# A change to a kernel

A Trainium2 kernel in raw Bass. Each change is traced through the code before it is run; then its result is given, and at the end why.

## The inputs

From the reference program:

~~~python
kernel_name = 'mk_flamingo_gated_d4_seqx_r4_42fd64'
~~~

The reference program's inputs, by name, type and shape:

~~~text
x: float32 [2, 1024, 256]
ctx_768: float32 [2, 77, 192]
mask_BxS2_bk0: bool [2, 77]
g_xattn: float32 [4]
g_ffn: float32 [4]
L0_xattn_ln1_g: float32 [256]
L0_xattn_ln1_b: float32 [256]
L0_xattn_ln2_g: float32 [192]
L0_xattn_ln2_b: float32 [192]
L0_xattn_Wq: float32 [256, 256]
L0_xattn_bq: float32 [256]
L0_xattn_Wk: float32 [192, 256]
L0_xattn_bk: float32 [256]
L0_xattn_Wv: float32 [192, 256]
L0_xattn_bv: float32 [256]
L0_xattn_Wo: float32 [256, 256]
L0_xattn_bo: float32 [256]
L0_ffn_gate_w: float32 [8, 256]
L0_ffn_gate_bias: float32 [8]
L0_ffn_Wu: float32 [8, 1024, 256]
L0_ffn_bu: float32 [8, 1024]
L0_ffn_Wd: float32 [8, 256, 1024]
L0_ffn_bd: float32 [8, 256]
L0_ffn_sWu: float32 [1024, 256]
L0_ffn_sbu: float32 [1024]
L0_ffn_sWd: float32 [256, 1024]
L0_ffn_sbd: float32 [256]
L1_xattn_ln_x_g: float32 [192]
L1_xattn_ln_x_b: float32 [192]
L1_xattn_ln_l_g: float32 [256]
L1_xattn_ln_l_b: float32 [256]
L1_xattn_qn_g: float32 [64]
L1_xattn_kn_g: float32 [64]
L1_xattn_Wq: float32 [256, 256]
L1_xattn_Wkv: float32 [512, 192]
L1_xattn_Wlkv: float32 [512, 256]
L1_xattn_Wo: float32 [256, 256]
L1_xattn_bo: float32 [256]
L1_ffn_gate_w: float32 [8, 256]
L1_ffn_gate_b: float32 [8]
L1_ffn_expert_w: float32 [8, 256, 256]
L1_ffn_expert_b: float32 [8, 256]
L2_xattn_Wq: float32 [256, 256]
L2_xattn_bq: float32 [256]
L2_xattn_Wk: float32 [192, 256]
L2_xattn_bk: float32 [256]
L2_xattn_Wv: float32 [192, 256]
L2_xattn_bv: float32 [256]
L2_xattn_Wo: float32 [256, 256]
L2_xattn_bo: float32 [256]
L2_xattn_ln_gamma: float32 [256]
L2_xattn_ln_beta: float32 [256]
L2_ffn_Wg: float32 [256, 1024]
L2_ffn_bg: float32 [1024]
L2_ffn_Wu: float32 [256, 1024]
L2_ffn_bu: float32 [1024]
L2_ffn_Wd: float32 [1024, 256]
L2_ffn_bd: float32 [256]
L2_ffn_Wq: float32 [256, 512]
L2_ffn_keys: float32 [4, 64, 2, 64]
L2_ffn_down_embed: float32 [1024, 256]
L2_ffn_up_embed: float32 [1024, 256]
L3_xattn_Wq: float32 [256, 512]
L3_xattn_Wk: float32 [192, 512]
L3_xattn_Wv: float32 [192, 512]
L3_xattn_Wo: float32 [512, 256]
L3_xattn_bo: float32 [256]
L3_ffn_W1: float32 [8, 256, 1024]
L3_ffn_b1: float32 [8, 1024]
L3_ffn_W2: float32 [8, 1024, 256]
L3_ffn_b2: float32 [8, 256]
L3_ffn_Wr: float32 [256, 8]
L3_ffn_br: float32 [8]
~~~

## The kernel

This version passes the check below. Parts that the changes do not touch are left out, as marked.

~~~python
import concourse.bass as bass
from concourse import mybir
from concourse.alu_op_type import AluOpType as ALU
from contextlib import ExitStack
F32 = mybir.dt.float32
F32R = mybir.dt.float32r
U32 = mybir.dt.uint32
U8 = mybir.dt.uint8
ACT = mybir.ActivationFunctionType
X_AXIS = mybir.AxisListType.X
P = 128
B, S, D = 2, 1024, 256
# ... lines 13 to 18 left out
CTOK = CT * P
# ... lines 20 to 25 left out
WB = 1024
# ... lines 27 to 45 left out
        self.it, self.free, self.done, self.over = it, free, None, False
# ... lines 47 to 63 left out
    def __init__(self, kind, phases, tile=0, c=0, b=0, layer=0, key=0, item=0, h=0, name="", gain=None, second=False,
                 big=False, whole=False, final=False):
        self.kind, self.phases, self.tile, self.c, self.b, self.layer, self.key = kind, phases, tile, c, b, layer, key
        self.item, self.h, self.name, self.gain, self.second = item, h, name, gain, second
        self.big, self.whole, self.final = big, whole, final
# ... lines 69 to 71 left out
    def raised(self, name, by=1):
        if name not in self.counts or self.counts[name] >= 2000:
            n = sum(k[0] == name for k in self.sems)
            self.sems[name, n] = self.semaphore(f"{name}_{n}")
            self.sems[name, -1] = self.sems[name, n]
            self.counts[name] = 0
        self.counts[name] += by
        return (self.sems[name, -1], self.counts[name])
class Steps:
    def __init__(self, signals, name):
        self.signals, self.name, self.at = signals, name, None
    def next(self):
        self.at = self.signals.raised(self.name)
        return (self.at[0], 1)
def along(ap, axis, n):
    u = ap.unsqueeze(axis)
    shape = list(u.shape)
    shape[axis] = n
    return u.to_broadcast(shape)
# ... lines 91 to 98 left out
    def small(job, at, offsets=None):
# ... lines 100 to 102 left out
    def weights(name, at, hi_at, whole=False):
        job = Job("weight", 3, name=name, whole=whole)
        return small(job, at, [0, max(0, hi_at - at), max(0, hi_at - at)])
    def experts(layer, b, at, pace=1):
# ... lines 107 to 124 left out
    def tokens(key, c, at, gain=None, second=False):
# ... lines 126 to 200 left out
            e = small(Job("peer", 17, tile=b * TPB + i, key=5, final=i == TPB - 1), s + pace * i)
# ... lines 202 to 223 left out
def build_program(nc, A):
    ctx = ExitStack()
    with ctx:
# ... lines 227 to 239 left out
        raised = signals.raised
        X = sb("X", [P, TILES, D])
        XTh = sb("XT_hi", [P, KD, B * S], F32R)
        XTl = sb("XT_lo", [P, KD, B * S], F32R)
        def split_buffer(name, n):
            at = place[0]
            hi, lo = sb(f"{name}_hi", [P, n], F32R), sb(f"{name}_lo", [P, n], F32R)
            return hi, lo, sb(f"{name}_raw", [P, n], F32, at + 4 * n), at
        def weight_slot(name):
            hi, lo, raw, at = split_buffer(name, WB)
# ... lines 250 to 263 left out
        ONES = sb("ONES", [P, 1024], F32, keys1_at)
        MASK = sb("MASK", [P, 1024], F32, keys1_at + 4096)
        SIM = sb("SIM", [P, 8, 64], F32, keys1_at + 8192)
        GRID = sb("GRID", [P, 2, 256], F32, keys1_at + 10240)
        EXB = sb("EXB", [P, 64 + 256 + 32], F32, keys1_at + 12288)
        RY = sb("RY", [P, 4, 64], F32, keys1_at + 13696)
# ... lines 270 to 288 left out
        iota = sb("iota", [P, 64])
        rank8 = sb("rank8", [P, 8])
# ... lines 291 to 306 left out
        I8f = sb("I8f", [P, 8, 8])
        T8 = sb("T8", [P, 4, 8])
        CA = sb("CA", [P, 4, 8])
        CX = sb("CX", [P, 4, 16])
        pz = sb("pz", [P, 16])
# ... lines 312 to 329 left out
        W, at = {}, {"keys1_region": [], "keys23": [], "scratch": [], "router": [], "ones": []}
# ... lines 331 to 800 left out
        def plan_mlp(j, p):
            if p < 2:
# ... lines 803 to 816 left out
                j.w.hold.until(j.up[-1])
# ... lines 818 to 820 left out
            j.left = [raised("mlp_down_done") for _ in range(2)]
            for h in j.hs:
                h.until(j.left[1])
            j.wd.hold.until(j.left[1])
# ... lines 825 to 834 left out
        def plan_keys(j, p):
            j.old = at["scratch"] + at["keys1_region"]
            j.loaded = raised("keys_load", 16)
            at["keys"] = j.loaded
        def plan_peer(j, p):
            c = j.tile // CT
            if p == 0:
# ... lines 842 to 844 left out
                j.w.hold.until(j.q_done)
# ... lines 846 to 853 left out
                j.ps3.until(j.sim_at)
            elif p == 3:
                pass
            elif p == 4:
                j.grid = raised("grid_picked")
            elif p == 5:
                j.shifted, j.exp = raised("scores_shifted"), raised("score_exp")
# ... lines 861 to 884 stand in the diff
                        at["keys1_region"] = [j.dense]
            elif p == 14:
                j.wd = [W["pd_0"], W["pd_1"]]
                j.pd, j.pd_done, j.silu = [], [], []
                for i in range(2):
                    j.pd.append(small_banks.take())
                    j.pd_done.append(raised("peer_down_done"))
                    j.silu.append(raised("peer_silu"))
                    j.pd[i].until(j.silu[i])
                    j.wd[i].hold.until(j.pd_done[i])
                xt_free[c] = [j.pd_done[1]]
                j.weighted = raised("dense_weighted")
                j.hs.until(j.weighted)
            elif p == 15:
# ... lines 899 to 904 left out
                j.S.until(j.s_turned[1])
            else:
# ... lines 907 to 909 left out
                j.wu.hold.until(j.projected)
# ... lines 911 to 916 left out
        PLAN = {"load": plan_load, "context": plan_context, "context0": plan_context0, "context1": plan_context1,
                "context2": plan_context2, "context3": plan_context3, "weight": plan_weight, "tokens": plan_tokens,
                "attention": plan_attention, "keys1": plan_keys1, "query1": plan_query1, "head1": plan_head1,
                "out1": plan_out1, "router": plan_router, "expert": plan_expert, "linear": plan_linear,
                "mlp": plan_mlp, "keys": plan_keys, "peer": plan_peer, "store": plan_store}
        for j, p in order:
            PLAN[j.kind](j, p)
        def product(e, out, lhs, rhs, first, last):
# ... lines 925 to 928 left out
        def xt(k, lo, hi):
# ... lines 930 to 932 left out
        def tensor(e):
# ... lines 934 to 936 left out
            def wait_weights(job):
                e.wait_ge(*job.hi)
                e.wait_ge(*job.lo)
# ... lines 940 to 942 left out
            def wait_free(hold):
                for t in hold.free:
                    e.wait_ge(*t)
# ... lines 946 to 959 left out
            def project_out(j, w, w0, n):
# ... lines 961 to 964 left out
                hi, lo = j.ot.it
# ... lines 966 to 975 left out
            for j, p in order:
# ... lines 977 to 1077 left out
                elif kind == "attention":
# ... lines 1079 to 1107 left out
                    elif layer == 2:
                        if p in (2, 3):
# ... lines 1110 to 1113 left out
                            for g in (2 * p - 4, 2 * p - 3):
                                wait_free(j.pss[g])
                                lo = 64 * (g % 2)
# ... lines 1117 to 1293 left out
                elif kind == "mlp":
# ... lines 1295 to 1306 left out
                    else:
                        wait_weights(j.wd)
                        d0 = j.item % 2 * 512
                        for f in range(2):
                            e.wait_ge(*j.hi[f])
                            e.wait_ge(*j.lo[f])
# ... lines 1313 to 1323 left out
                elif kind == "peer":
# ... lines 1325 to 1352 left out
                    elif p == 16:
                        e.wait_ge(*j.wu.loaded)
                        wait_free(j.po)
                        for i in range(8):
                            if i % 4 == 0:
                                e.wait_ge(*j.s_at[i // 4])
                            m = e.matmul(j.po.it[:, 0:D], j.ST.it[:, i * P:(i + 1) * P],
                                         j.wu.hold.it[3][:, i * D:(i + 1) * D], start=i == 0, stop=i == 7)
                        m.then_inc(j.projected[0], 1)
        def scalar(e):
            steps = Steps(signals, "scalar_step")
            def wait_free(hold):
                for t in hold.free:
                    e.wait_ge(*t)
            def key_values(j, parts, slot):
# ... lines 1368 to 1370 left out
                e.activation(V1[0:parts, slot, :], j.ps.it[0:parts, D:2 * D], ACT.Copy).then_inc(j.v_at[0], 1)
                wait_free(j.kn)
                e.activation(j.kn.it[0:parts, 0:D], j.ps.it[0:parts, 0:D], ACT.Copy).then_inc(j.raw[0], 1)
                e.activation(j.kn.it[0:parts, D:2 * D], j.ps.it[0:parts, 0:D], ACT.Square).then_inc(j.squared[0], 1)
            def key_columns(j, parts, key0):
                e.wait_ge(*j.turned)
                e.activation(KT1[:, :, key0:key0 + parts],
                             j.ps2.it[:, 0:2 * P].rearrange("p (e k) -> p e k", e=2)[:, :, 0:parts], ACT.Copy,
                             scale=col("kng")).then_inc(j.kt_at[0], 1)
            def out_high(j, n):
                wait_free(j.ot)
                e.activation(j.ot.it[0][:, 0:n * P], j.ops.it[:, 0:n * P], ACT.Copy).then_inc(j.ot_hi[0], 1)
            for j, p in order:
# ... lines 1384 to 1388 left out
                elif kind == "context":
                    if p == 0:
# ... lines 1391 to 1393 left out
                        m.then_inc(j.raw[0], 1)
# ... lines 1395 to 1397 left out
                            for k, n in ((0, P), (1, DC - P)):
                                m = e.activation(dst[0:n, k, :], j.ps2.it[0:n, k * B * KC:(k + 1) * B * KC], ACT.Identity,
                                                 scale=col(scale, k, n), bias=col(bias, k, n))
                        m.then_inc(j.done[0], 1)
                elif kind == "context0":
                    if p == 1:
                        for i in range(2):
# ... lines 1405 to 1410 stand in the diff
                    elif p == 3:
                        key_columns(j, KC, S)
                elif kind == "keys1":
                    if p == 0:
                        key_values(j, P, j.tile % TPB)
                    elif p == 2:
                        key_columns(j, P, j.tile % TPB * P)
                elif kind == "context2":
                    if p == 1:
                        e.wait_ge(*j.added)
                        e.wait_ge(*j.zeroed)
                        vv = j.kv.it[0:KC, D:2 * D].rearrange("p (q two d) -> p q two d", two=2, d=16)
                        for i in range(2):
                            m = e.activation(V2[:, :, i, 16 * i:16 * i + 16], vv[:, :, i, :], ACT.Copy)
# ... lines 1425 to 1429 left out
                elif kind == "context3":
                    if p == 3:
# ... lines 1432 to 1434 left out
                        e.activation(V3[:, :], j.ps2.it[0:KC, :], ACT.Copy).then_inc(j.v_at[0], 1)
                elif kind == "tokens":
                    if p == j.phases - 1:
                        for t in j.old:
                            e.wait_ge(*t)
                        for k in range(KD):
                            hi = XTh[:, k, j.c * CTOK:(j.c + 1) * CTOK]
                            e.wait_ge(*j.turned[k])
                            if j.gain:
# ... lines 1444 to 1447 left out
                                e.activation(hi, j.y[k].it[:, :], ACT.Copy).then_inc(j.hi[k][0], 1)
                            else:
                                e.activation(hi, j.ps[k].it[:, :], ACT.Copy).then_inc(j.hi[k][0], 1)
                elif kind == "attention":
                    layer = j.layer
                    if layer == 0:
                        if p == 0:
                            e.wait_ge(*j.q_done)
                            wait_free(j.qs)
                            e.activation(j.qs.it[:, 0:D], j.ps.it[:, 0:D], ACT.Copy).then_inc(j.q_at[0], 1)
                        elif p == 2:
                            e.wait_ge(*j.top)
                            wait_free(j.pb)
                            e.activation(j.pb.it[:, 0:KC], j.ps3.it[:, 0:KC], ACT.Exp, bias=j.tn.it[:, 20:21],
                                         accum_out=j.tn.it[:, 0:1]).then_inc(j.exp[0], 1)
                        elif p == 4:
                            e.wait_ge(*j.p_turned)
                            wait_free(j.pT)
                            e.activation(j.pT.it[0:KC, 0:P], j.ps4.it[0:KC, 0:P], ACT.Copy).then_inc(j.pT_at[0], 1)
# ... lines 1467 to 1469 left out
                    elif layer == 2:
# ... lines 1471 to 1475 left out
                        elif p == 1:
                            e.wait_ge(*j.turned)
                            wait_free(j.qT)
                            e.activation(j.qT.it[:, 0:D], j.ps2.it[:, 0:D], ACT.Copy).then_inc(j.qT_at[0], 1)
                        elif p in (2, 3):
# ... lines 1481 to 1483 left out
                            for g in (2 * p - 4, 2 * p - 3):
                                e.wait_ge(*j.scored[g])
                                e.activation(j.pb.it[:, g * 4 * KC:(g + 1) * 4 * KC], j.pss[g].it[:, 0:4 * KC], ACT.Exp,
                                             scale=j.tn.it[:, 17:18]).then_inc(j.exp[g][0], 1)
                        elif p in (5, 6):
# ... lines 1489 to 1491 left out
                            e.activation(j.pT[g].it[0:KC, :], j.ps4[g].it[0:KC, :], ACT.Copy).then_inc(j.pT_at[g][0], 1)
# ... lines 1493 to 1495 left out
                    else:
                        if p == 0:
                            e.wait_ge(*j.q_done)
                            wait_free(j.qs)
                            e.activation(j.qs.it[:, :], j.ps.it[:, :], ACT.Copy).then_inc(j.q_at[0], 1)
                        elif p == 1:
                            e.wait_ge(*j.turned)
                            wait_free(j.qT)
                            e.activation(j.qT.it[:, :], j.ps2.it[:, :], ACT.Copy, scale=0.125).then_inc(j.qT_at[0], 1)
                        elif p == 2:
                            e.wait_ge(*j.shifted[1])
                            e.activation(j.pb.it[:, 0:8 * KC], j.pb.it[:, 0:8 * KC], ACT.Exp).then_inc(j.exp[0], 1)
                        elif p == 4:
                            e.wait_ge(*j.p_turned[0])
                            wait_free(j.pT[0])
                            e.activation(j.pT[0].it[0:KC, :], j.ps4[0].it[0:KC, :], ACT.Copy).then_inc(j.pT_at[0][0], 1)
# ... lines 1512 to 1514 left out
                elif kind == "query1":
                    if p == 0:
                        e.wait_ge(*j.q_done)
                        wait_free(j.qn)
                        e.activation(j.qn.it[:, 0:D], j.ps.it[:, 0:D], ACT.Copy).then_inc(j.raw[0], 1)
                        e.activation(j.qn.it[:, D:2 * D], j.ps.it[:, 0:D], ACT.Square).then_inc(j.squared[0], 1)
                elif kind == "head1":
                    if p == 0:
                        e.wait_ge(*j.top)
                        wait_free(j.pb)
                        for n in range(2):
                            e.activation(j.pb.it[:, n * 512:(n + 1) * 512], j.ps[n].it[:, :], ACT.Exp, bias=j.tn.it[:, 3:4],
                                         accum_out=j.tn.it[:, 4 + n:5 + n]).then_inc(j.exp[n][0], 1)
                        e.wait_ge(*j.q.sc_at)
                        e.activation(j.pb.it[:, S:S + KC], j.q.sc.it[:, j.h * KC:(j.h + 1) * KC], ACT.Exp, bias=j.tn.it[:, 3:4],
                                     accum_out=j.tn.it[:, 6:7]).then_inc(j.exp[2][0], 1)
                    elif p == 2:
                        for n in (0, 2):
# ... lines 1533 to 1536 left out
                            e.activation(j.pT[n].it[0:kp, 0:w], j.ps4[n].it[0:kp, 0:w], ACT.Copy).then_inc(j.pT_at[n][0], 1)
# ... lines 1538 to 1541 left out
                elif kind == "router":
                    if p == 0:
                        if j.layer == 0:
                            e.wait_ge(*j.logits)
                            e.activation(sm[:, 1, :], sm[:, 0, :], ACT.Tanh, scale=0.5).then_inc(j.exp[0], 1)
                        else:
                            e.wait_ge(*j.shifted)
                            e.activation(sm[:, 1, :], sm[:, 3, :], ACT.Exp).then_inc(j.exp[0], 1)
                    elif p == 2:
# ... lines 1551 to 1554 left out
                        e.activation(j.rwT.it[r0:r0 + ne, :], j.ps2.it[0:ne, :], ACT.Copy).then_inc(j.rwT_at[0], 1)
                elif kind == "expert":
                    if p < 8:
                        bias = col("bu0" if j.layer == 0 else "b13", j.item * 8 + p)
                        hh, hl, raw = j.hs[p].it
                        e.wait_ge(*j.up[p])
                        wait_free(j.hs[p])
                        e.activation(raw[:, :], j.ups[p].it[:, :], ACT.Gelu, bias=bias).then_inc(j.gelu[p][0], 1)
                        e.wait_ge(*j.gelu[p])
                        e.activation(hh[:, :], raw[:, :], ACT.Copy).then_inc(j.hi[p][0], 1)
                elif kind == "mlp":
                    if p < 2:
                        hh, hl, raw = j.hs[p].it
                        e.wait_ge(*j.up[2 * p])
                        wait_free(j.hs[p])
                        e.activation(raw[:, :], j.ps[2 * p].it[:, :], ACT.Silu,
                                     bias=col("bg2", j.item * 2 + p)).then_inc(j.silu[p][0], 1)
                        e.wait_ge(*j.prod[p])
                        e.activation(hh[:, :], raw[:, :], ACT.Copy).then_inc(j.hi[p][0], 1)
                elif kind == "peer":
                    if p == 0:
                        e.wait_ge(*j.q_done)
                        wait_free(j.qs)
                        e.activation(j.qs.it[:, :], j.ps.it[:, :], ACT.Copy).then_inc(j.q_at[0], 1)
                    elif p == 1:
                        e.wait_ge(*j.turned)
                        wait_free(j.qT)
                        e.activation(j.qT.it[:, :], j.ps2.it[:, :], ACT.Copy).then_inc(j.qT_at[0], 1)
                    elif p == 2:
                        e.wait_ge(*j.scored)
                        for t in j.scratch:
                            e.wait_ge(*t)
                        e.activation(SIM[:, :, :].rearrange("p a k -> p (a k)"), j.ps3.it[:, :], ACT.Copy).then_inc(j.sim_at[0], 1)
                    elif p == 5:
                        e.wait_ge(*j.shifted)
# ... lines 1590 to 1596 stand in the diff
                    elif p == 15:
                        wait_free(j.ST)
                        for i in range(2):
                            e.wait_ge(*j.s_turned[i])
                            e.activation(j.ST.it[:, i * 512:(i + 1) * 512], j.ps4[i].it[:, :], ACT.Copy).then_inc(j.s_at[i][0], 1)
        def vector(e):
            steps = Steps(signals, "vector_step")
            def wait_free(hold):
                for t in hold.free:
                    e.wait_ge(*t)
            def statistics(src, ln, n, parts, eps):
# ... lines 1608 to 1614 left out
                e.tensor_scalar(rs[0:parts, 0:n], mv[0:parts, 0:n, 1], LN_EPS, None, ALU.add).then_inc(eps[0], 1)
            def normalise(src, dst, ln, n, parts, normal):
                st6, mv, rs = ln
                for i in range(n):
                    m = e.tensor_scalar(dst(i), src(i), mv[0:parts, i, 0:1], rs[0:parts, i:i + 1], ALU.subtract, ALU.mult)
                m.then_inc(normal[0], 1)
            def head_norms(j, sq, parts, tn):
                e.wait_ge(*j.pow)
                e.tensor_scalar(tn[0:parts, 0:4], tn[0:parts, 0:4], 0.125, 1e-8, ALU.mult, ALU.max).then_inc(*steps.next())
                e.wait_ge(*steps.at)
                e.reciprocal(tn[0:parts, 4:8], tn[0:parts, 0:4]).then_inc(*steps.next())
                e.wait_ge(*steps.at)
                e.wait_ge(*j.raw)
                q3 = sq[0:parts, 0:D].rearrange("p (h d) -> p h d", d=64)
                e.tensor_tensor(q3, q3,
                                along(tn[0:parts, 4:8], 2, 64), ALU.mult).then_inc(j.normal[0], 1)
            def head_sums(j, sq, parts, tn):
                e.wait_ge(*j.squared)
                wait_free(j.tn)
                e.tensor_reduce(tn[0:parts, 0:4], sq[0:parts, D:2 * D].rearrange("p (h d) -> p h d", d=64), X_AXIS,
                                ALU.add).then_inc(j.summed[0], 1)
            def inverse_norm(j, tn, parts, factor):
# ... lines 1637 to 1639 left out
                return e.reciprocal(tn[0:parts, 1:2], tn[0:parts, 0:1])
            def out_low(j, n):
                e.wait_ge(*j.ot_hi)
                hi, lo = j.ot.it
                e.tensor_tensor(lo[:, 0:n * P], j.ops.it[:, 0:n * P], hi[:, 0:n * P].bitcast(F32),
                                ALU.subtract).then_inc(j.ot_lo[0], 1)
            def residual(j, layer):
                e.wait_ge(*j.projected)
                e.wait_ge(*j.row_added)
                e.scalar_tensor_tensor(X[:, j.tile, :], j.po.it[:, 0:D], tg[:, layer:layer + 1], X[:, j.tile, :],
                                       ALU.mult, ALU.add).then_inc(j.x_added[0], 1)
            def normal_p(j, pb, n, sums):
                tn = j.tn.it
                e.wait_ge(*j.exp[-1] if n == 16 else j.exp)
                p3 = pb[:, 0:n * KC].rearrange("p (h k) -> p h k", k=KC)
                e.tensor_reduce(tn[:, 0:n], p3, X_AXIS, ALU.add).then_inc(*steps.next())
                e.wait_ge(*steps.at)
                e.reciprocal(tn[:, 28:28 + n], tn[:, 0:n]).then_inc(*steps.next())
                e.wait_ge(*steps.at)
                e.tensor_tensor(p3, p3, along(tn[:, 28:28 + n], 2, KC), ALU.mult).then_inc(j.normal[0], 1)
            for j, p in order:
                kind, b = j.kind, j.b
                if kind == "load":
                    if p == 1:
# ... lines 1664 to 1670 left out
                        e.tensor_scalar(maskn[:, :, :], maskf[:, :, :], -1.0, FLT_MAX, ALU.add, ALU.mult).then_inc(*steps.next())
# ... lines 1672 to 1685 left out
                elif kind == "context0":
                    if p == 2:
                        e.wait_ge(*j.row)
                        for i in range(2):
                            e.wait_ge(*j.v_done[i])
                            e.tensor_tensor(V0[:, i, :], j.pv[i].it[0:KC, 0:D], j.r.it[0:KC, 0:D],
                                            ALU.add).then_inc(j.v_at[i][0], 1)
# ... lines 1693 to 1728 left out
                elif kind == "weight":
                    if p == 2 and not j.whole:
                        hi, lo, raw = j.hold.it[0:3]
                        e.wait_ge(*j.hi)
                        e.tensor_tensor(lo[:, :], raw[:, :], hi[:, :].bitcast(F32), ALU.subtract).then_inc(j.lo[0], 1)
                elif kind == "tokens":
# ... lines 1735 to 1751 left out
                    else:
                        for k in range(KD):
                            hi, lo = (x[:, k, j.c * CTOK:(j.c + 1) * CTOK] for x in (XTh, XTl))
# ... lines 1755 to 1842 left out
                elif kind == "query1":
# ... lines 1844 to 1852 left out
                    else:
                        bb = j.tile // TPB
                        s3 = j.sc.it[:, :].rearrange("p (h k) -> p h k", k=KC)
# ... lines 1856 to 1889 left out
                elif kind == "router":
# ... lines 1891 to 1914 left out
                    elif p == 1:
# ... lines 1916 to 1945 left out
                        if j.layer == 0:
                            e.tensor_tensor(lf[4][:, 0:CT], L[2][:, :, 0], L[2][:, :, 1], ALU.add).then_inc(*steps.next())
                            e.wait_ge(*steps.at)
                            e.tensor_scalar(lf[4][:, 0:CT], lf[4][:, 0:CT], 1e-6, None, ALU.add).then_inc(*steps.next())
# ... lines 1950 to 1953 left out
                        e.tensor_scalar(RW[:, j.c, :, 0:ne], L[1], gate, None, ALU.mult).then_inc(j.rw[0], 1)
                    elif p == 3:
                        for i in range(2):
# ... lines 1957 to 1961 left out
                            e.tensor_tensor(x2, x2, j.ps3[i].it[:, :], ALU.add).then_inc(j.x_added[i][0], 1)
                elif kind == "expert":
                    if p < 8:
                        hh, hl, raw = j.hs[p].it
                        e.wait_ge(*j.hi[p])
                        e.tensor_tensor(hl[:, :], raw[:, :], hh[:, :].bitcast(F32), ALU.subtract).then_inc(j.lo[p][0], 1)
                    elif p == 15:
                        e.wait_ge(*j.rw)
                        for i, t in enumerate(tiles_of(j.c)):
# ... lines 1971 to 1973 left out
                            e.scalar_tensor_tensor(X[:, t, :], acc[i // 2][:, i % 2 * D:(i % 2 + 1) * D],
                                                   RW[:, j.c, i, j.item:j.item + 1], X[:, t, :], ALU.mult,
                                                   ALU.add).then_inc(j.x_added[i][0], 1)
                elif kind == "linear":
# ... lines 1978 to 1981 left out
                    e.scalar_tensor_tensor(X[:, t, :], j.ps[p].it[:, 0:D], RW[:, j.c, p, 2 * j.item:2 * j.item + 1], X[:, t, :],
                                           ALU.mult, ALU.add).then_inc(j.x_half[p][0], 1)
                    e.wait_ge(*j.x_half[p])
                    e.scalar_tensor_tensor(X[:, t, :], j.ps[p].it[:, D:2 * D], RW[:, j.c, p, 2 * j.item + 1:2 * j.item + 2],
                                           X[:, t, :], ALU.mult, ALU.add).then_inc(j.x_added[p][0], 1)
                elif kind == "mlp":
                    if p < 2:
                        hh, hl, raw = j.hs[p].it
                        e.wait_ge(*j.silu[p])
                        e.wait_ge(*j.up[2 * p + 1])
                        e.scalar_tensor_tensor(raw[:, :], j.ps[2 * p + 1].it[:, :], col("bu2", j.item * 2 + p), raw[:, :],
                                               ALU.add, ALU.mult).then_inc(j.prod[p][0], 1)
                        e.wait_ge(*j.hi[p])
                        e.tensor_tensor(hl[:, :], raw[:, :], hh[:, :].bitcast(F32), ALU.subtract).then_inc(j.lo[p][0], 1)
                    else:
                        for i, t in enumerate(tiles_of(j.c)):
# ... lines 1998 to 2000 left out
                            e.scalar_tensor_tensor(X[:, t, :], acc[i // 2][:, i % 2 * D:(i % 2 + 1) * D], tg[:, 6:7], X[:, t, :],
                                                   ALU.mult, ALU.add).then_inc(j.x_added[i][0], 1)
                elif kind == "peer":
                    g4 = GRID[:, 0, :].rearrange("p (h a b) -> p h a b", a=8, b=8)
                    gh = [GRID[:, i, :].rearrange("p (h c) -> p h c", h=4) for i in range(2)]
                    sel = GRID[:, 1, :]
                    if p == 3:
# ... lines 2008 to 2015 left out
                        for h in range(4):
                            e.tensor_tensor(g4[:, h, :, :], along(V8[:, h, :], 2, 8), along(V8[:, 4 + h, :], 1, 8), ALU.add)
                        e.wait_ge(*steps.at)
                        e.tensor_copy(I8f[:, :, :], I8[:, :, :]).then_inc(*steps.next())
                    elif p == 4:
                        e.wait_ge(*steps.at)
                        for h in range(4):
                            m = e.max(T8[:, h, :], gh[0][:, h, :])
                        m.then_inc(*steps.next())
                        e.wait_ge(*steps.at)
                        for h in range(4):
                            m = e.match_replace(gh[1][:, h, :], T8[:, h, :], gh[0][:, h, :], -FLT_MAX)
                        m.then_inc(*steps.next())
                        e.wait_ge(*steps.at)
                        e.tensor_tensor(sel, sel, GRID[:, 0, :], ALU.not_equal).then_inc(*steps.next())
                        e.wait_ge(*steps.at)
                        e.tensor_reduce(CA[:, :, :].rearrange("p h a -> p (h a)"), sel.rearrange("p (h b) -> p h b", b=8),
                                        X_AXIS, ALU.add).then_inc(j.grid[0], 1)
                    elif p == 5:
                        e.tensor_tensor(EXB[:, 0:64].rearrange("p (h k) -> p h k", h=4), SIM[:, 0:4, 0:16],
                                        along(V8[:, 0:4, 0], 2, 16), ALU.subtract)
                        e.tensor_tensor(EXB[:, 64:320].rearrange("p (h k) -> p h k", h=4), SIM[:, 4:8, :],
                                        along(V8[:, 4:8, 0], 2, 64), ALU.subtract)
                        e.tensor_tensor(EXB[:, 320:352].rearrange("p (h k) -> p h k", h=4), T8[:, :, :], along(T8[:, :, 0], 2, 8),
                                        ALU.subtract)
                        e.tensor_tensor(gh[0], gh[0], along(T8[:, :, 0], 2, 64), ALU.subtract).then_inc(j.shifted[0], 1)
                    elif p == 6:
                        oh = ONES[:, 0:512].rearrange("p (h x a) -> p h x a", h=4, x=16)
                        e.wait_ge(*j.grid)
                        for h in range(4):
                            m = e.tensor_tensor(oh[:, h], along(iota[:, 0:16], 2, 8), along(I8f[:, h, :], 1, 16), ALU.is_equal)
                        m.then_inc(*steps.next())
                        e.wait_ge(*steps.at)
                        for h in range(4):
                            m = e.tensor_tensor(oh[:, h], oh[:, h], along(CA[:, h, :], 1, 16), ALU.mult)
                        m.then_inc(*steps.next())
                        e.wait_ge(*steps.at)
                        e.tensor_reduce(CX[:, :, :].rearrange("p h x -> p (h x)"), ONES[:, 0:512].rearrange("p (h a) -> p h a", a=8),
                                        X_AXIS, ALU.add).then_inc(*steps.next())
# ... lines 2055 to 2110 stand in the diff
                        e.wait_ge(*j.dense)
                        e.tensor_tensor(j.S.it[:, 0:1024], j.S.it[:, 0:1024], j.hs.it[:, 0:1024], ALU.mult).then_inc(j.weighted[0], 1)
                    elif p == 16:
                        e.wait_ge(*j.projected)
                        e.wait_ge(*j.x_old)
                        e.scalar_tensor_tensor(X[:, j.tile, :], j.po.it[:, 0:D], tg[:, 6:7], X[:, j.tile, :], ALU.mult,
                                               ALU.add).then_inc(j.x_added[0], 1)
        def gpsimd(e):
            def wait_free(hold):
                for t in hold.free:
                    e.wait_ge(*t)
            def root(rs, power, done):
                e.tensor_tensor(rs, rs, power, ALU.pow).then_inc(done[0], 1)
            def add_row(j, layer):
                e.wait_ge(*j.x_old)
                e.wait_ge(*j.x_seen)
                e.tensor_tensor(X[:, j.tile, :], X[:, j.tile, :], row(f"bo{layer}"), ALU.add).then_inc(j.row_added[0], 1)
            for j, p in order:
# ... lines 2129 to 2144 left out
                        parts = P if kind == "keys1" else KC
                        e.wait_ge(*j.summed)
                        root(j.tn.it[0:parts, 0:4], half[0:parts, 4:8], j.pow)
                elif kind == "context2":
                    if p == 0:
                        for t in j.region:
                            e.wait_ge(*t)
                        e.memset(V2[:, :, :, :], 0.0).then_inc(j.zeroed[0], 1)
# ... lines 2153 to 2163 stand in the diff
                        root(j.ln.it[2][:, 0:CT], half[:, 0:CT], j.pow)
                    elif p == 1 and j.second:
                        e.wait_ge(*j.eps2)
                        root(j.ln.it[2][:, 0:CT], half[:, 0:CT], j.pow2)
                elif kind == "attention":
                    if j.layer == 2:
                        if p == 0:
                            e.wait_ge(*j.squared)
                            root(j.tn.it[:, 16:17], half[:, 4:5], j.pow)
                        elif p == 8:
                            e.wait_ge(*j.z_at)
                            e.tensor_tensor(j.z.it[:, 0:D], j.z.it[:, 0:D], row("bo2"), ALU.add).then_inc(j.z_row[0], 1)
# ... lines 2176 to 2178 left out
                        elif p == 10:
                            e.wait_ge(*j.z_gamma)
                            e.tensor_tensor(j.z.it[:, 0:D], j.z.it[:, 0:D], row("beta2"), ALU.add).then_inc(j.z_beta[0], 1)
# ... lines 2182 to 2184 left out
                            e.tensor_tensor(X[:, j.tile, :], X[:, j.tile, :], j.z.it[:, 0:D], ALU.add).then_inc(j.x_added[0], 1)
# ... lines 2186 to 2190 left out
                        root(j.tn.it[:, 0:4], half[:, 4:8], j.pow)
                elif kind == "out1":
                    if p == 0:
                        add_row(j, 1)
                elif kind == "mlp":
                    if p == 2 and j.rows:
                        for i, t in enumerate(tiles_of(j.c)):
# ... lines 2198 to 2230 stand in the diff
            def wait_free(hold):
                for t in hold.free:
                    e.wait_ge(*t)
            def load_halves(w, name, token):
                w3 = w.it[:, 0:1024].rearrange("p (k n) -> p k n", k=2)
                wait_free(w)
                e.dma_start(w3[:, 0, :], A[name][0:P, :]).then_inc(token[0], 16)
                e.dma_start(w3[0:DC - P, 1, :], A[name][P:DC, :]).then_inc(token[0], 16)
            for j, p in order:
                kind = j.kind
                if kind == "load" and p == 0:
# ... lines 2242 to 2248 left out
                    e.dma_start(iota[:, :], A["iota"]).then_inc(j.const[0], 16)
                    e.dma_start(rank8[:, :], A["rank8"]).then_inc(j.const[0], 16)
# ... lines 2251 to 2255 left out
                elif kind == "weight":
                    if p == 0:
                        wait_free(j.hold)
                        hi, lo, raw, whole, load_name = j.hold.it
                        if j.whole:
                            e.dma_start(whole[:, :], A["up_embed"]).then_inc(j.loaded[0], 16)
                        else:
                            e.dma_start(raw[:, :], A["blocks"][BLOCKS.index(j.name)]).then_inc(j.loaded[0], 16)
                elif kind == "context0" and p == 0:
                    load_halves(j.w, "ctxw0", j.loaded)
                    wait_free(j.r)
                    e.dma_start(j.r.it[0:KC, 0:D], A["ctxrows"][0:1, :].rearrange("a d -> (a d)").partition_broadcast(KC)).then_inc(j.row[0], 16)
                elif kind == "context1" and p == 0:
                    load_halves(j.w, "ctxw1", j.loaded)
                elif kind == "context2" and p == 0:
                    load_halves(j.w, "ctxw2", j.loaded)
# ... lines 2272 to 2278 left out
                elif kind == "keys":
                    for t in j.old:
                        e.wait_ge(*t)
                    e.dma_start(KEYS[:, :, :].rearrange("p j k -> p (j k)"), A["keys"]).then_inc(j.loaded[0], 16)
# ... lines 2283 to 2293 left out
def lay_out(np, inputs):
# ... lines 2295 to 2299 left out
        at = 0
# ... lines 2301 to 2335 left out
        at, n = COLS[name]
# ... lines 2337 to 2359 left out
    return {
# ... lines 2361 to 2364 left out
        "iota": np.tile(np.arange(64, dtype=np.float32), (P, 1)),
        "rank8": np.tile(np.arange(8, dtype=np.float32) - 100, (P, 1)),
# ... lines 2367 to 2391 left out
~~~

## The check

Each version is built for the chip and then run in the instruction-level simulator with its race detector on. The run must end, and the outputs must be finite and agree with the reference within bounds. A version can fail by a data race, a semaphore race, a deadlock, NaN or inf, wrong values, a read of memory that it has not written, or a refusal by the build. The simulator fills memory that was never written with NaN and refuses most reads of bytes that still belong to an earlier tile.

## Change 1, to the kernel above

~~~diff
--- before.py
+++ after.py
@@ -861,24 +861,13 @@
             elif p == 6:
                 pass
             elif p in (7, 8):
-                if p == 7:
-                    j.ones, j.ranked = [], []
-                for _ in range(2):
-                    j.ones.append(raised("ones_made"))
-                    j.ranked.append(raised("ones_ranked"))
+                pass
             elif p == 9:
-                j.ex_at = raised("ex_scaled")
-                j.ry_at = raised("ry_done")
+                j.scaled = raised("ex_scaled")
                 j.S, j.hs = p_ring.take(), p_ring.take()
-                j.outer, j.product, j.added = [raised("outer_done")], [], []
             elif p < 14:
-                h = p - 10
-                j.product.append(raised("dense_product"))
-                if h > 0:
-                    j.added.append(raised("dense_added"))
-                if h < 3:
-                    j.outer.append(raised("outer_done"))
-                else:
+                if p == 13:
+                    j.product = raised("dense_product")
                     j.dense = raised("dense_done")
                     at["scratch"] = [j.dense]
                     if j.final:
@@ -1405,6 +1394,10 @@
                             e.wait_ge(*j.k_done[i])
                             e.activation(kT0[:, i, :, :].rearrange("p b k -> p (b k)"), j.ps[i].it[:, 0:B * KC], ACT.Identity,
                                          bias=col("bk0", i)).then_inc(j.k_at[i][0], 1)
+                elif kind == "weight":
+                    if p == 1 and not j.whole:
+                        e.wait_ge(*j.loaded)
+                        e.activation(j.hold.it[0][:, :], j.hold.it[2][:, :], ACT.Copy).then_inc(j.hi[0], 1)
                 elif kind == "context1":
                     if p == 1:
                         key_values(j, KC, TPB)
@@ -1590,7 +1583,7 @@
                         e.activation(EXB[:, :], EXB[:, :], ACT.Exp)
                         e.activation(GRID[:, 0, :], GRID[:, 0, :], ACT.Exp).then_inc(j.exp[0], 1)
                     elif p == 14:
-                        e.wait_ge(*j.product[3])
+                        e.wait_ge(*j.product)
                         for i in range(2):
                             e.wait_ge(*j.pd_done[i])
                             e.activation(j.hs.it[:, i * 512:(i + 1) * 512], j.pd[i].it[:, :], ACT.Silu).then_inc(j.silu[i][0], 1)
@@ -2055,56 +2048,60 @@
                         e.wait_ge(*steps.at)
                         e.tensor_scalar(CX[:, :, :], CX[:, :, :], -100.0, None, ALU.add).then_inc(*steps.next())
                         e.wait_ge(*steps.at)
-                    elif p in (7, 8, 9):
-                        if p > 7:
-                            e.wait_ge(*j.ranked[2 * p - 15])
-                            m = e.tensor_reduce(RY[:, 2 * p - 16:2 * p - 14, :].rearrange("p h y -> p (h y)"),
-                                                ONES[:, :].rearrange("p (c b) -> p c b", b=8), X_AXIS, ALU.add)
-                            m.then_inc(*(steps.next() if p == 8 else (j.ry_at[0], 1)))
-                            if p == 8:
-                                e.wait_ge(*steps.at)
-                        if p < 9:
-                            for i in range(2):
-                                h = 2 * p - 14 + i
-                                oy = ONES[:, i * 512:(i + 1) * 512].rearrange("p (y b) -> p y b", b=8)
-                                e.tensor_tensor(oy, along(iota[:, 0:64], 2, 8), along(I8f[:, 4 + h, :], 1, 64),
-                                                ALU.is_equal).then_inc(j.ones[h][0], 1)
-                        else:
-                            e.wait_ge(*j.exp)
-                            e.tensor_reduce(pz[:, 0:4], EXB[:, 320:352].rearrange("p (h k) -> p h k", h=4), X_AXIS,
-                                            ALU.add).then_inc(*steps.next())
-                            e.tensor_tensor(GRID[:, 0, :], GRID[:, 0, :], sel, ALU.mult)
-                            e.wait_ge(*steps.at)
-                            e.reciprocal(pz[:, 4:8], pz[:, 0:4]).then_inc(*steps.next())
-                            e.wait_ge(*steps.at)
-                            ex = EXB[:, 0:64].rearrange("p (h k) -> p h k", h=4)
-                            e.tensor_tensor(ex, ex, along(pz[:, 4:8], 2, 16), ALU.mult).then_inc(j.ex_at[0], 1)
-                            t8 = T8[:, :, :].rearrange("p h a -> p (h a)")
-                            e.tensor_reduce(t8, GRID[:, 0, :].rearrange("p (h b) -> p h b", b=8), X_AXIS,
-                                            ALU.add).then_inc(*steps.next())
-                            e.wait_ge(*steps.at)
-                            e.scalar_tensor_tensor(t8, I8f[:, 0:4, :].rearrange("p h a -> p (h a)"), 16.0, t8, ALU.is_ge,
-                                                   ALU.mult).then_inc(*steps.next())
-                            e.wait_ge(*steps.at)
-                            e.tensor_tensor(T8[:, :, :], T8[:, :, :], along(pz[:, 4:8], 2, 8), ALU.mult).then_inc(*steps.next())
-                            e.wait_ge(*steps.at)
-                            e.tensor_reduce(pz[:, 8:9], t8, X_AXIS, ALU.add).then_inc(*steps.next())
+                    elif p in (7, 8):
+                        g = p - 7
+                        for i in range(2):
+                            oy = ONES[:, i * 512:(i + 1) * 512].rearrange("p (y b) -> p y b", b=8)
+                            e.tensor_tensor(oy, along(iota[:, 0:64], 2, 8), along(I8f[:, 4 + 2 * g + i, :], 1, 64),
+                                            ALU.is_equal).then_inc(*steps.next())
+                        e.wait_ge(*steps.at)
+                        oy = ONES[:, :].rearrange("p (y b) -> p y b", b=8)
+                        e.tensor_tensor(oy, oy, along(rank8[:, :], 1, 128), ALU.mult).then_inc(*steps.next())
+                        e.wait_ge(*steps.at)
+                        e.tensor_reduce(RY[:, 2 * g:2 * g + 2, :].rearrange("p h y -> p (h y)"), oy, X_AXIS,
+                                        ALU.add).then_inc(*steps.next())
+                        e.wait_ge(*steps.at)
+                    elif p == 9:
+                        e.wait_ge(*j.exp)
+                        e.tensor_reduce(pz[:, 0:4], EXB[:, 320:352].rearrange("p (h k) -> p h k", h=4), X_AXIS,
+                                        ALU.add).then_inc(*steps.next())
+                        e.tensor_tensor(GRID[:, 0, :], GRID[:, 0, :], sel, ALU.mult)
+                        e.wait_ge(*steps.at)
+                        e.reciprocal(pz[:, 4:8], pz[:, 0:4]).then_inc(*steps.next())
+                        t8 = T8[:, :, :].rearrange("p h a -> p (h a)")
+                        e.tensor_reduce(t8, GRID[:, 0, :].rearrange("p (h b) -> p h b", b=8), X_AXIS, ALU.add)
+                        e.wait_ge(*steps.at)
+                        ex = EXB[:, 0:64].rearrange("p (h k) -> p h k", h=4)
+                        e.tensor_tensor(ex, ex, along(pz[:, 4:8], 2, 16), ALU.mult).then_inc(j.scaled[0], 1)
+                        e.wait_ge(*j.scaled)
+                        e.scalar_tensor_tensor(t8, I8f[:, 0:4, :].rearrange("p h a -> p (h a)"), 16.0, t8, ALU.is_ge,
+                                               ALU.mult).then_inc(*steps.next())
+                        e.wait_ge(*steps.at)
+                        e.tensor_tensor(T8[:, :, :], T8[:, :, :], along(pz[:, 4:8], 2, 8), ALU.mult).then_inc(*steps.next())
+                        e.wait_ge(*steps.at)
+                        e.tensor_reduce(pz[:, 8:9], t8, X_AXIS, ALU.add).then_inc(*steps.next())
                     elif p in (10, 11, 12, 13):
                         h = p - 10
                         s3, b3 = (x.it[:, 0:1024].rearrange("p (x y) -> p x y", y=64) for x in (j.S, j.hs))
-                        m3 = (MASK if h % 2 == 0 else ONES)[:, :].rearrange("p (x y) -> p x y", y=64)
+                        m3 = MASK[:, :].rearrange("p (x y) -> p x y", y=64)
+                        ex = EXB[:, 0:64].rearrange("p (h k) -> p h k", h=4)
+                        ey = EXB[:, 64:320].rearrange("p (h k) -> p h k", h=4)
                         if h == 0:
                             e.wait_ge(*steps.at)
-                            e.wait_ge(*j.ry_at)
                             wait_free(j.S)
-                        if h > 2:
-                            e.wait_ge(*j.added[0])
+                            wait_free(j.hs)
+                        e.tensor_tensor(b3, along(ex[:, h, :], 2, 64), along(ey[:, h, :], 1, 16), ALU.mult)
                         e.tensor_tensor(m3, along(CX[:, h, :], 2, 64), along(RY[:, h, :], 1, 16), ALU.is_gt).then_inc(*steps.next())
                         e.wait_ge(*steps.at)
-                        e.wait_ge(*j.outer[h])
-                        e.tensor_tensor(s3 if h == 0 else m3, m3, b3, ALU.mult).then_inc(j.product[h][0], 1)
+                        if h == 0:
+                            e.tensor_tensor(s3, m3, b3, ALU.mult).then_inc(*steps.next())
+                            e.wait_ge(*steps.at)
+                        else:
+                            e.tensor_tensor(m3, m3, b3, ALU.mult).then_inc(*(steps.next() if h < 3 else (j.product[0], 1)))
+                            e.wait_ge(*(steps.at if h < 3 else j.product))
+                            e.tensor_tensor(s3, s3, m3, ALU.add).then_inc(*steps.next())
+                            e.wait_ge(*steps.at)
                         if h == 3:
-                            e.wait_ge(*j.added[2])
                             e.tensor_tensor(j.S.it[:, 1023:1024], j.S.it[:, 1023:1024], pz[:, 8:9], ALU.add).then_inc(j.dense[0], 1)
                     elif p == 14:
                         e.wait_ge(*j.silu[1])
@@ -2153,11 +2150,6 @@
                     elif p == 1:
                         e.wait_ge(*j.squared)
                         root(j.tn.it[0:KC, 0:1], half[0:KC, 4:5], j.pow)
-                elif kind == "weight":
-                    if p == 1 and not j.whole:
-                        hi, lo, raw = j.hold.it[0:3]
-                        e.wait_ge(*j.loaded)
-                        e.tensor_copy(hi[:, :], raw[:, :]).then_inc(j.hi[0], 1)
                 elif kind == "tokens":
                     if p == 0:
                         e.wait_ge(*j.eps)
@@ -2198,33 +2190,6 @@
                             e.wait_ge(*j.x_old[i])
                             e.wait_ge(*j.x_seen[i])
                             e.tensor_tensor(X[:, t, :], X[:, t, :], row("bd2"), ALU.add).then_inc(j.rows[i][0], 1)
-                elif kind == "peer":
-                    if p in (7, 8):
-                        for i in range(2):
-                            h = 2 * p - 14 + i
-                            oy = ONES[:, i * 512:(i + 1) * 512].rearrange("p (y b) -> p y b", b=8)
-                            e.wait_ge(*j.ones[h])
-                            e.tensor_tensor(oy, oy, along(rank8[:, :], 1, 64), ALU.mult).then_inc(j.ranked[h][0], 1)
-                    elif p in (9, 10, 11, 12, 13):
-                        s3, b3 = (x.it[:, 0:1024].rearrange("p (x y) -> p x y", y=64) for x in (j.S, j.hs))
-                        h = p - 9
-                        if p > 10:
-                            m3 = (MASK if (p - 10) % 2 == 0 else ONES)[:, :].rearrange("p (x y) -> p x y", y=64)
-                        if p < 13:
-                            ex = EXB[:, 0:64].rearrange("p (h k) -> p h k", h=4)
-                            ey = EXB[:, 64:320].rearrange("p (h k) -> p h k", h=4)
-                            if h == 0:
-                                e.wait_ge(*j.ex_at)
-                                wait_free(j.hs)
-                            else:
-                                e.wait_ge(*j.product[h - 1])
-                            e.tensor_tensor(b3, along(ex[:, h, :], 2, 64), along(ey[:, h, :], 1, 16),
-                                            ALU.mult).then_inc(j.outer[h][0], 1)
-                        if p > 10:
-                            e.wait_ge(*j.product[p - 10])
-                            if p > 11:
-                                e.wait_ge(*j.added[p - 12])
-                            e.tensor_tensor(s3, s3, m3, ALU.add).then_inc(j.added[p - 11][0], 1)
         def sync(e):
             xv = A["x"].rearrange("b (n p) d -> p (b n) d", p=P)
             out_v = A["out"].rearrange("b (n p) d -> p (b n) d", p=P)
~~~

### Trace

1. Hunks in order.
- Plan, peer p 7 to 13: `ones_made`, `ones_ranked`, `ry_done`, `outer_done` and `dense_added` go. `j.scaled` replaces `j.ex_at`, and one `j.product` replaces the list of four.
- Scalar, weight p 1: new `activation(j.hold.it[0], j.hold.it[2], ACT.Copy)`, which raises `j.hi`.
- Scalar, peer p 14: waits on the single `j.product`.
- Vector, peer p 7 to 13: takes over the rank multiply on ONES, the outer product into `j.hs` and the adds into `j.S`. The order inside p 9 changes. MASK now serves all four heads.
- Gpsimd: the weight copy is removed.
- Gpsimd: the peer block is removed.

2. Plan counts. `j.product` is raised once, at p 13, and incremented once, at h = 3 through `(j.product[0], 1)`. `j.scaled` is raised once at p 9 and incremented once. `j.dense` is unchanged. No printed wait still names `ex_at`, `ry_at`, `outer`, `added`, `ones` or `ranked`. The totals agree.

3. Weight copy on ScalarE. Can hi be written while TensorE still reads the previous weight? Sync does `wait_free(j.hold)` before the raw DMA, and the copy waits for `j.loaded`, which is 16 increments of that DMA. The old readers are therefore finished. `split_buffer` puts raw at `at + 4 * n`, past hi, so the copy does not overlap its source. VectorE then waits on `j.hi` and writes lo. The source is F32 and the destination F32R, as in the expert's `hh` activation. Both operands are in SBUF, legal for ScalarE.

4. Can this new scalar wait close a cycle? The scalar queue now stops at `j.loaded` where it did not before. The load is issued by sync at the same job's p 0, after releases that belong to jobs planned earlier. Each queue walks the same `order`. The printed lines show no dependence of such a release on a later scalar instruction. The name behind `j.hi` is assigned in lines left out; the old increment is removed, so only one producer remains for it here.

5. Peer p 7, g = 0. Two writes, ONES[0:512] and ONES[512:1024], take steps s1 and s2; the wait is on s2. VectorE is strict FIFO, so s2 covers s1. The multiply views ONES as 128 by 8 and rank8 as `along(rank8, 1, 128)`, giving 128 by 8 as well. It is waited on before the reduce, which fills RY[:, 0:2, :], 128 values for 128 groups. The reduce is waited on too. At p 8, g = 1, the heads are I8f[4+2] and I8f[4+3], the RY rows are 2:4, and ONES is overwritten after the previous reduce has ended. The rank8 DMA raises `j.const`, as iota's does, and iota is already read by VectorE; the VectorE wait on `j.const` is not among the printed lines. The numbers match the old rank product.

6. Peer p 9, line by line. Call the first step s.
- `e.wait_ge(*j.exp)`: the EXB and GRID exponentials are finished.
- `tensor_reduce(pz[:, 0:4], ...)` raises s.
- `e.tensor_tensor(GRID[:, 0, :], GRID[:, 0, :], sel, ALU.mult)` raises nothing.
- `e.wait_ge(*steps.at)` waits for s, which belongs to the instruction in front of the GRID multiply.
- `reciprocal(pz[:, 4:8], ...)` raises s + 1.
- `tensor_reduce(t8, GRID[:, 0, :]..., X_AXIS, ALU.add)` reads all 256 GRID values.
- only then `e.wait_ge(*steps.at)`, for s + 1.

7. Is the GRID multiply ordered before the t8 reduce? The wait for s passes once the pz reduce finishes; the multiply comes after it and may still be writing. The reciprocal's own completion would imply the multiply's, but its wait stands after the reduce. No other wait lies between. In the old text the sequence was reciprocal, wait for s + 1, ex multiply, then t8 reduce, so s + 1 covered the GRID write. Moving the reduce ahead of that wait removes the cover.

8. Does the engine's queue order close it? The Trainium skill, in its VectorE page, says the DRAIN does not make a same-engine read-after-write safe and that the compiler treats such a dependence as needing a semaphore. It also reports that one intervening DVE op removes the measured staleness, and the reciprocal is such an op. That is a measurement of timing on the chip, not a semaphore ordering, and a race detector working on ordering has none here. GRID[:, 0, :] is written by one instruction and read by a later one with no wait for anything at or after the writer. The suspicion stands.

9. The rest of p 9. The ex multiply waits for s + 1, so pz[4:8] is ready. `j.scaled` is incremented after the t8 reduce in FIFO order, so its wait covers the T8 write before `scalar_tensor_tensor` reads t8. The next two steps are each waited on, and the pz[8:9] reduce is waited on at h = 0 of p 10.

10. Peer p 10 to 13. At h = 0, `wait_free` covers `j.S` and `j.hs`. The outer product into b3 has no increment, but m3's is_gt behind it does, and that wait covers both. Then s3 = m3·b3 is waited on. At h = 1, b3 and MASK are rewritten after their readers finished; the product is waited on, then the add. At h = 3, `j.product` is waited on, the add is waited on, and the last column is updated, raising `j.dense`. ScalarE at p 14 overwrites `j.hs` after `j.product`, the last read of b3. The shapes are 16 by 64 throughout. Here the un-incremented write is covered, unlike GRID in step 6.

11. Values: CX > RY, the sum over heads and the T8 correction keep their arithmetic, so wrong values or NaN are not expected. The one fault found is the unguarded read of GRID after write on VectorE, which every peer tile repeats. It is fixed by program order rather than by schedule, so a detector should meet it at the first peer tile. The doubt is whether the detector accepts the intervening reciprocal as enough. The forecast is a data race.

Verdict before the run: it fails with a data race (chance of passing: 17 in 100).

### Result

The version failed with a data race.

~~~text
RaceCondition: Single-core race (core 0)
READ(GRID_116) without proper synchronization with prior op WRITE(GRID_116) which is DVE instruction #1562, but this READ is only synchronized with DVE instructions through #1561.
Prior Instruction I-31145 : DVE TensorTensor out=[dt.float32@GRID_116_set:[[512, 128], [1, 256]]] in=[dt.float32@GRID_116_set:[[512, 128], [1, 256]], dt.float32@GRID_116_set+256:[[512, 128], [1, 256]]] op=AluOpType.mult 
Current Instruction I-31148 : DVE TensorReduce out=[dt.float32@T8_163_set:[[32, 128], [1, 32]]] in=[dt.float32@GRID_116_set:[[512, 128], [8, 32], [1, 8]]] op=AluOpType.add axis=AxisListType.X 
~~~

## Trying a fix

Step 7 found it: GRID_116 is written by the multiply, DVE #1562 (I-31145), and read by the t8 reduce (I-31148), synchronized only through #1561, the pz reduce. The reciprocal's wait must precede the read.

~~~diff
--- before.py
+++ after.py
@@ -2070,6 +2070,6 @@
                         e.reciprocal(pz[:, 4:8], pz[:, 0:4]).then_inc(*steps.next())
                         t8 = T8[:, :, :].rearrange("p h a -> p (h a)")
+                        e.wait_ge(*steps.at)
                         e.tensor_reduce(t8, GRID[:, 0, :].rearrange("p (h b) -> p h b", b=8), X_AXIS, ALU.add)
-                        e.wait_ge(*steps.at)
                         ex = EXB[:, 0:64].rearrange("p (h k) -> p h k", h=4)
                         e.tensor_tensor(ex, ex, along(pz[:, 4:8], 2, 16), ALU.mult).then_inc(j.scaled[0], 1)
~~~

The reciprocal follows the GRID multiply on VectorE, so waiting for its increment covers that write before the t8 reduce reads it. The ex multiply follows the reduce, and the wait on `j.scaled` covers both T8 and EXB. No increment is added or lost, and no wait can close a cycle. The remaining risk is a second fault in the ScalarE weight copy or the later heads; the printed waits there look complete. Chance of passing: 90 in 100.

The patched version passed the check.

The run confirms that waiting for the reciprocal before the `t8` reduce satisfies the check; the patched version was not run on a chip. The patch cures the fault. It gives up issuing that reduce ahead of the wait, but keeps it ahead of the `ex` multiply. In the cause, "must precede the read" is too strong: a wait on an increment given to the multiply itself would do. The ScalarE weight copy was not tested alone.

## Why change 1 failed

The deciding rule comes from the message, and the VectorE page of the Trainium skill agrees: queue order does not order a same-engine read after a write. Before the change, the reciprocal's wait and the `ex` multiply stood before the `t8` reduce, so the reciprocal's completion covered the GRID write. Given the staleness measurement in step 8, harm on a chip is unclear; not run.

The trace in hindsight. The forecast of a data race was right, and steps 6 and 7 decided it. The result settles the doubt of steps 8 and 11: the intervening reciprocal does not satisfy the detector. One sentence of step 2 is false as written: the printed ScalarE code at `context2` p 1 still has `e.wait_ge(*j.added)`. That `j` is a `context2` job, not a peer job, so the peer totals are not affected. Step 4 rests on printed lines only and leaves part of the order and the `j.hi` plan open, as step 5 does for the VectorE wait on `j.const`. The patched version, which changes none of those, raised no complaint there in the simulator.

To carry over. When a VectorE instruction is moved ahead of a wait, list the earlier writes that this wait was covering, and check that each one the moved instruction reads is still covered by a wait or an explicit drain ahead of it, for example a wait on the write itself or on a later compute instruction of the same queue.
